# adaLN block: gated sequence mixer followed by top-8 mixture of experts

A Trainium2 kernel in Tile, and a series of changes to it. Each change is traced through the code, then its result is given.

Four batches of 512 tokens pass through a `sequence` generator of four segments: modulation and norm, projections and convolutions, routing with scatter, and combine weights with the shared expert. The segments of neighbouring batches are interleaved, and `behind` adds issue-order edges on one engine while the framework supplies the waits for data. Routing computes a slot for each of the eight chosen experts of a token, and GpSimd scatters token rows into a DRAM table, one table per two batches. `experts` runs matmuls over 64-row own blocks and 128-row overflow blocks, and `combine` gathers the results and sums them with their weights; a `dense` branch runs when the overflow blocks do not suffice. Most temporary tiles of `sequence` come from `own`, which gives each tag one slot per batch parity, so tiles of one tag and parity follow one another in the order of the code.

## The inputs

The reference program's inputs, by name, type and shape:

~~~text
L0_attn_x: float32 [4, 512, 128]
L0_attn_norm_w: float32 [128]
L0_attn_in_w: float32 [512, 128]
L0_attn_in_b: float32 [512]
L0_attn_dwa_k: float32 [256, 1, 4]
L0_attn_dwa_b: float32 [256]
L0_attn_A: float32 [256, 16]
L0_attn_Bm: float32 [16, 256]
L0_attn_sym_k: float32 [256, 1, 9]
L0_attn_sym_b: float32 [256]
L0_attn_pw_w: float32 [256, 256]
L0_attn_pw_b: float32 [256]
L0_attn_ha_w: float32 [128, 256]
L0_attn_ha_b: float32 [128]
L0_attn_hb_w: float32 [128, 256]
L0_attn_hb_b: float32 [128]
L0_attn_fuse_w: float32 [256, 256]
L0_attn_fuse_b: float32 [256]
L0_attn_out_w: float32 [128, 256]
L0_attn_out_b: float32 [128]
L0_ffn_router_w: float32 [160, 128]
L0_ffn_expert_bias: float32 [160]
L0_ffn_w_gate: float32 [160, 64, 128]
L0_ffn_w_down: float32 [160, 128, 64]
L0_ffn_w_gate_shared: float32 [64, 128]
L0_ffn_w_down_shared: float32 [128, 64]
L0_c: float32 [4, 128]
L0_wmod: float32 [128, 768]
~~~

## The kernel

This version passes the check below.

~~~python
from contextlib import ExitStack, nullcontext
import concourse.bass as bass
import concourse.tile as tile
from concourse import mybir
from concourse._compat import with_exitstack
from concourse.bass import ds, ts
from concourse.masks import make_identity
F32 = mybir.dt.float32
BF16 = mybir.dt.bfloat16
I32 = mybir.dt.int32
U32 = mybir.dt.uint32
AF = mybir.ActivationFunctionType
ALU = mybir.AluOpType
AX = mybir.AxisListType
PSUM = bass.MemoryType.PSUM
P = 128
B, L, D = 4, 512, 128
DI, DS, DC = 256, 16, 4
KS = 2 * DC + 1
PAD = KS // 2
E, INTER, TOPK = 160, 64, 8
ROUTED_SCALE = 2.5
BLK = 64
NPAIR = E // 2
NOV = 56
GP = 8
OWN = E * BLK
ROWS = OWN + NOV * P
NGO = NPAIR // GP
NCH, ECH = 4, E // 4
JCH = ECH // 2
NT = L // P
MARK = 2.0**23
VECS = {}
MATS = {}
def _columns(table, widths):
    at = 0
    for name, n in widths:
        table[name] = slice(at, at + n)
        at += n
    return at
NVEC = _columns(
    VECS,
    [
        ("cT", B), ("norm_w", 1), ("in_b", 4), ("dwa_k", 2 * DC), ("dwa_b", 2), ("sym_k", 2 * KS),
        ("sym_b", 2), ("pw_b", 2), ("ha_b", 1), ("hb_b", 1), ("fuse_b", 2),
    ],
)
NMAT = _columns(
    MATS,
    [
        ("out_wT", 2 * D), ("router_wT", E), ("w_gsT", INTER), ("A", 2 * DS), ("BmT", 2 * DS),
        ("in_wT", 2 * DI), ("pw_w", 2 * DI), ("ha_wT", DI), ("hb_wT", DI),
        ("fuse_wT", 2 * DI),
    ],
)
NKEEP = MATS["BmT"].stop
@with_exitstack
def adaln_block(
    ctx: ExitStack, tc: tile.TileContext, x_rows, vecs, wmod, mats, lines, w_gd, w_dsT, w_ov, out_rows
):
    nc = tc.nc
    const = ctx.enter_context(tc.tile_pool(name="const", bufs=1))
    work = ctx.enter_context(tc.tile_pool(name="work", bufs=2))
    moe = ctx.enter_context(tc.tile_pool(name="moe", bufs=2))
    ps_m = [ctx.enter_context(tc.tile_pool(name=f"ps_m{i}", bufs=2, space=PSUM)) for i in range(2)]
    ps_x = ctx.enter_context(tc.tile_pool(name="ps_x", bufs=2, space=PSUM))
    ps_y = ctx.enter_context(tc.tile_pool(name="ps_y", bufs=2, space=PSUM))
    dram = ctx.enter_context(tc.tile_pool(name="dram", bufs=1, space=bass.MemoryType.DRAM))
    def rows_of(t, b):
        return t[ds(b * L, L), :].rearrange("(t p) f -> p t f", t=NT)
    def bank(i, name):
        return ps_m[i % 2].tile([P, 512], F32, tag="a", name=name)
    def tiles(ap):
        return ap.rearrange("p (t f) -> p t f", t=NT)
    def own(b, shape, dtype, tag, name):
        return work.tile(shape, dtype, tag=f"{tag}{b % 2}", name=f"{name}_{b}", bufs=1)
    def resident(g, shape, name):
        return const.tile(shape, F32, tag=f"w{g}", name=name)
    x_sb = [work.tile([P, NT, D], F32, tag="base", name=f"x{b}", bufs=B) for b in range(B)]
    vec = const.tile([P, NVEC], F32, name="vec")
    nc.sync.dma_start(vec, vecs)
    nc.sync.dma_start(x_sb[0], rows_of(x_rows, 0))
    early = resident(NGO - 2, [P, 2 * GP * P], "early")
    zero, silu_t, wmod_sb = early[:, 0 : 4 * D], early[:, ds(4 * D, 4 * D)], early[:, ds(8 * D, 6 * D)]
    nc.scalar.dma_start(wmod_sb, wmod)
    mat0 = resident(NGO - 1, [P, NMAT - NKEEP], "mat0")
    nc.sync.dma_start(mat0, mats[:, ds(NKEEP, NMAT - NKEEP)])
    mat = const.tile([P, NKEEP], F32, name="mat")
    nc.sync.dma_start(mat, mats[:, 0:NKEEP])
    line = own(1, [1, E + D], F32, "low", "line")
    nc.scalar.dma_start(line, lines)
    wds = const.tile([INTER, D], F32, name="wds")
    nc.scalar.dma_start(wds, w_dsT)
    nc.sync.dma_start(x_sb[1], rows_of(x_rows, 1))
    nc.vector.memset(zero, 0.0)
    tables, results = [], []
    for i in range(2):
        t = dram.tile([ROWS, D], F32, tag=f"table{i}", name=f"table{i}")
        tables.append(t)
        t = dram.tile([ROWS, D], F32, tag=f"result{i}", name=f"result{i}")
        results.append(t)
    def clear(i):
        nc.sync.dma_start(
            tables[i].rearrange("(p i r) f -> p i (r f)", p=P, r=4),
            zero.unsqueeze(1).to_broadcast([P, ROWS // P // 4, 4 * D]),
        )
    clear(0)
    for b in range(2, B):
        nc.sync.dma_start(x_sb[b], rows_of(x_rows, b))
    clear(1)
    def v(name, i=0):
        at = VECS[name].start + i
        return vec[:, at : at + 1]
    def m(name):
        at = MATS[name]
        if at.start < NKEEP:
            return mat[:, at]
        return mat0[:, at.start - NKEEP : at.stop - NKEEP]
    ident = const.tile([P, P], F32, name="ident")
    make_identity(nc, ident)
    ones_e = const.tile([P, E], F32, name="ones_e")
    nc.vector.memset(ones_e, 1.0)
    ones = ones_e[0:1, 0:P]
    minus_half = const.tile([P, NT], F32, name="minus_half")
    nc.vector.memset(minus_half, -0.5)
    epsilon = {}
    for eps in (1e-5, 1e-6):
        epsilon[eps] = const.tile([P, 1], F32, tag=f"eps{eps}", name=f"eps{len(epsilon)}")
        nc.vector.memset(epsilon[eps], eps)
    ones16 = const.tile([P, P], BF16, name="ones16")
    nc.vector.memset(ones16, 1.0)
    tri = const.tile([P, P], BF16, name="tri")
    nc.gpsimd.affine_select(
        out=tri, in_=ones16, compare_op=ALU.is_gt, fill=0.0, base=0, pattern=[[1, P]], channel_multiplier=-1
    )
    mark = const.tile([P, P], BF16, name="mark")
    nc.vector.tensor_scalar_mul(mark, ident, MARK)
    i_e = own(1, [P, E], I32, "s", "i_e")
    nc.gpsimd.iota(i_e, pattern=[[1, E]], base=0, channel_multiplier=0)
    i_q = const.tile([P, 1], I32, name="i_q")
    nc.gpsimd.iota(i_q, pattern=[[0, 1]], base=0, channel_multiplier=1)
    key_own = const.tile([P, E], F32, name="key_own")
    nc.vector.tensor_copy(key_own, i_e)
    far = const.tile([P, E], F32, name="far")
    nc.vector.tensor_scalar(far, key_own, -float(BLK), float(OWN - BLK), ALU.mult, ALU.add)
    nc.vector.tensor_scalar_mul(key_own, key_own, 2.0**15 + BLK)
    iota_q = const.tile([P, 1], F32, name="iota_q")
    nc.vector.tensor_copy(iota_q, i_q)
    short = const.tile([1, 2], I32, name="short")
    silu_c = const.tile([P, B], F32, name="silu_c")
    nc.scalar.activation(silu_c, vec[:, VECS["cT"]], AF.Silu)
    silu_t = silu_t.rearrange("p (b c) -> p b c", b=B)
    nc.vector.tensor_copy(silu_t, silu_c.unsqueeze(2).to_broadcast([P, B, P]))
    gb_tok = const.tile([P, B, D], F32, name="gb_tok")
    def away_from_zero(b, g):
        sign = own(b, [P, D], F32, "fm", "sign")
        nc.vector.tensor_scalar(sign, g, 0.0, 2.0, ALU.is_ge, ALU.mult)
        size = own(b, [P, D], F32, "s", "size")
        nc.vector.scalar_tensor_tensor(size, g, -1.0, g, ALU.mult, ALU.max)
        nc.vector.tensor_scalar_max(size, size, 0.25)
        nc.vector.scalar_tensor_tensor(g, sign, -1.0, size, ALU.add, ALU.mult)
    def modulation(b):
        mod = own(b, [P, 5, D], F32, "mod", "mod")
        for i in range(2):
            pm = bank(b, f"pm{b}_{i}")
            nc.tensor.matmul(pm[:, 0 : 3 * D], silu_t[:, b, :], wmod_sb[:, ds(i * 3 * D, 3 * D)], start=True, stop=True)
            n = (3 - i) * D
            nc.scalar.copy(mod[:, ds(3 * i, 3 - i), :].rearrange("p k f -> p (k f)"), pm[:, 0:n])
            if i:
                nc.scalar.copy(gb_tok[:, b, :], pm[:, ds(2 * D, D)])
            nc.vector.tensor_scalar_add(mod[:, 3 * i + 1, :], mod[:, 3 * i + 1, :], 1.0)
            away_from_zero(b, gb_tok[:, b, :] if i else mod[:, 2, :])
        return mod
    def wide(ap):
        return ap.unsqueeze(1).to_broadcast([P, NT, D])
    def inverse_root(early_norm, out, x, scale, eps):
        if early_norm:
            nc.vector.tensor_scalar(out, x, scale, eps, ALU.mult, ALU.add)
            nc.gpsimd.tensor_tensor(out, out, minus_half, ALU.pow)
        else:
            nc.scalar.activation(out, x, AF.Sqrt, bias=epsilon[eps], scale=scale)
            nc.vector.reciprocal(out, out)
    def normed(b, x, name):
        st = own(b, [P, NT, 6], F32, "st", f"st_{name}")
        mv = own(b, [P, NT, 2], F32, "mv", f"mv_{name}")
        with behind(b - 1, "conv") if name == "a" else nullcontext():
            for t in range(NT):
                nc.vector.bn_stats(st[:, t, :], x[:, t, :])
                nc.vector.bn_aggr(mv[:, t, :], st[:, t, :])
        rs = own(b, [P, NT], F32, "rs", f"rs_{name}")
        inverse_root(b == 0 or (b == 1 and name == "a"), rs, mv[:, :, 1], 1.0, 1e-5)
        off = own(b, [P, NT], F32, "off", f"off_{name}")
        nc.vector.scalar_tensor_tensor(off, mv[:, :, 0], -1.0, rs, ALU.mult, ALU.mult)
        u = own(b, [P, NT, D], F32, "u", f"u_{name}")
        for t in range(NT):
            if b == 0 and t % 2 == 0:
                nc.vector.tensor_scalar(
                    u[:, t, :], x[:, t, :], rs[:, t : t + 1], off[:, t : t + 1], ALU.mult, ALU.add
                )
            else:
                nc.scalar.activation(
                    u[:, t, :], x[:, t, :], AF.Identity, bias=off[:, t : t + 1], scale=rs[:, t : t + 1]
                )
        return u
    def keep_warm(n, t):
        pw = ps_x.tile([P, 512], F32, tag="x", name=f"pw_{t.name}")
        for _ in range(n):
            nc.tensor.matmul(pw[:, 0:256], ident, t.rearrange("p t f -> p (t f)")[:, 0:256], start=True, stop=True)
    ready, halves, keep, last = {}, {}, {}, {}
    def behind(b, what):
        return tc.issue_after(last[what, b].ins) if (what, b) in last else nullcontext()
    def behind_first(b, what):
        return behind(0, what) if b == 1 else nullcontext()
    def sequence(b):
        x = x_sb[b]
        with behind(b - 1, "conv"):
            mod = modulation(b)
        u = normed(b, x, "a")
        h = own(b, [P, NT, D], F32, "h", "h")
        nc.vector.tensor_mul(u, u, wide(mod[:, 1, :]))
        last["h", b] = nc.vector.tensor_add(h, u, wide(mod[:, 0, :]))
        if b == 0:
            keep_warm(6, h)
        ssq = own(b, [P, NT], F32, "ssq", "ssq")
        hn = own(b, [P, NT, D], F32, "u", "hn")
        for t in range(NT):
            nc.scalar.activation(hn[:, t, :], h[:, t, :], AF.Square, accum_out=ssq[:, t : t + 1])
        rr = own(b, [P, NT], F32, "rs", "rr")
        inverse_root(b < 2, rr, ssq, 1.0 / D, 1e-6)
        px = bank(b, f"px_h{b}")
        for t in range(NT):
            nc.scalar.activation(hn[:, t, :], h[:, t, :], AF.Copy, scale=rr[:, t : t + 1])
            nc.tensor.transpose(px[:, ts(t, P)], hn[:, t, :], ident)
        hf = own(b, [P, L], F32, "fm", "hf")
        nc.scalar.copy(hf, px)
        yield
        val = own(b, [P, 2, L + 2 * PAD], F32, "val", "val")
        nc.vector.memset(val[:, :, 0:PAD], 0.0)
        nc.vector.memset(val[:, :, PAD + L :], 0.0)
        low = own(b, [P, L], F32, "low", "low")
        nc.vector.memset(low[:, 0:2], 0.0)
        nc.vector.memset(low[:, L - 2 : L], 0.0)
        def spare(pool, tag, name):
            return pool.tile([P, 512], F32, tag=tag, name=name) if b < 2 else bank(b, name)
        def project(ph, o):
            nc.tensor.matmul(ph, in_wn[:, ts(o, P)], hf, start=True, stop=True)
            return ph
        gate = own(b, [P, 2, L], F32, "gate", "gate")
        with behind(b - 1, "out"):
            for c in (1, 0):
                ph = project(bank(b, f"ph{b}_{2 + c}"), 2 + c)
                nc.scalar.activation(val[:, c, PAD : PAD + L], ph, AF.Identity, bias=v("in_b", 2 + c))
        with behind_first(b, "rank"):
            for o in range(2):
                ph = project(spare(ps_x, "x", f"ph{b}_{o}"), o)
                nc.scalar.activation(gate[:, o, :], ph, AF.Sigmoid, bias=v("in_b", o))
        out_bg = own(b, [P, D], F32, "out_bg", "out_bg")
        nc.vector.tensor_mul(out_bg, out_bt, mod[:, 2, :])
        nc.vector.tensor_mul(h, h, wide(mod[:, 2, :]))
        out_wg = own(b, [P, 2, D], F32, "out_wg", "out_wg")
        nc.vector.tensor_mul(out_wg, out_wT, mod[:, 2, :].unsqueeze(1).to_broadcast([P, 2, D]))
        s = own(b, [P, 2, L], F32, "s", "s")
        pu = bank(b, f"pu{b}")
        with behind_first(b, "turned"):
            for c in range(2):
                nc.tensor.matmul(pu, taps[:, c, :], val[:, c, PAD : PAD + L], start=(c == 0), stop=(c == 1))
        for k in range(DC):
            at, to, n = ds(32 * k, 32), max(0, 1 - k), L - abs(k - 1)
            with behind_first(b, "prob"):
                nc.scalar.copy(low[at, to : to + n], pu[at, to + k - 1 : to + k - 1 + n])
        pc = spare(ps_y, "y", f"pc{b}")
        for k in range(KS):
            with behind_first(b, "turned" if k < 3 else "logits0" if k < 5 else "logits1"):
                nc.tensor.matmul(pc, dia[:, k, :], val[:, 0, k : k + L], start=(k == 0), stop=(k == KS - 1))
        with behind(b - 1, "h2"):
            nc.vector.tensor_scalar(s[:, 1, :], val[:, 1, 0:L], v("sym_k", KS), v("sym_b", 1), ALU.mult, ALU.add)
        for k in range(1, KS):
            with behind(b - 1, "h2" if k < 3 else "slots"):
                last["conv", b] = nc.vector.scalar_tensor_tensor(
                    s[:, 1, :], val[:, 1, k : k + L], v("sym_k", KS + k), s[:, 1, :], ALU.mult, ALU.add
                )
        nc.scalar.activation(s[:, 1, :], s[:, 1, :], AF.Silu)
        last["silu", b] = nc.scalar.activation(s[:, 0, :], pc, AF.Silu, bias=v("sym_b", 0))
        nc.vector.tensor_add(h, h, x)
        nc.vector.tensor_add(h, h, wide(out_bg))
        for o in range(2):
            py = bank(b, f"py{b}_{o}")
            with behind_first(b, "rank"):
                nc.tensor.matmul(py, w_low[:, ts(o, P)], low, start=True, stop=False)
            for c in (1, 0):
                nc.tensor.matmul(py, w_sym[:, c, ts(o, P)], s[:, c, :], start=False, stop=(c == 0))
            nc.vector.scalar_tensor_tensor(
                gate[:, o, :], py, bias_y[:, o : o + 1], gate[:, o, :], ALU.add, ALU.mult
            )
        po = tiles(bank(b, f"po{b}"))
        for t in range(NT):
            for c in range(2):
                last["out", b] = nc.tensor.matmul(
                    po[:, t, :], gate[:, c, ts(t, P)], out_wg[:, c, :], start=(c == 0), stop=(c == 1)
                )
        yield
        x1 = x
        nc.vector.tensor_add(x1, po, h)
        if b == 0:
            keep_warm(6, x1)
        u = normed(b, x1, "f")
        px = bank(b, f"px_g{b}")
        for t in range(NT):
            last["turned", b] = nc.tensor.transpose(px[:, ts(t, P)], u[:, t, :], ident)
        h2f = own(b, [P, L], F32, "fm", "h2f")
        shift, scale = mod_f[:, b : b + 1], mod_f[:, B + b : B + b + 1]
        if b == 0:
            nc.vector.tensor_scalar(h2f[:, 0 : L // 2], px[:, 0 : L // 2], scale, shift, ALU.mult, ALU.add)
            nc.scalar.activation(h2f[:, L // 2 :], px[:, L // 2 :], AF.Identity, bias=shift, scale=scale)
        else:
            nc.scalar.activation(h2f, px, AF.Identity, bias=shift, scale=scale)
        prob = own(b, [P, NT, E], F32, "s", "prob")
        for half in range(2):
            pl = bank(b, f"pl{b}_{half}")
            for i in range(2):
                t = 2 * half + i
                for part in range(3):
                    nc.tensor.matmul(
                        pl[:, ts(i, E)], ones16[0:1, :], bias_r[:, part, :], start=(part == 0), stop=False
                    )
                last[f"logits{half}", b] = nc.tensor.matmul(
                    pl[:, ts(i, E)], h2f[:, ts(t, P)], m("router_wT"), start=False, stop=True
                )
            last["prob", b] = nc.scalar.activation(
                prob[:, ds(2 * half, 2), :], pl[:, 0 : 2 * E].rearrange("p (i e) -> p i e", i=2), AF.Sigmoid
            )
        top = own(b, [P, NT, TOPK], F32, "top", "top")
        repl = own(b, [P, NT, E], F32, "gate", "repl")
        chosen = own(b, [P, NT, E], BF16, "out_wg", "chosen")
        for half in range(2):
            for t in (2 * half, 2 * half + 1):
                nc.vector.max(out=top[:, t, :], in_=prob[:, t, :])
                nc.vector.match_replace(
                    out=repl[:, t, :], in_to_replace=top[:, t, :], in_values=prob[:, t, :], imm_value=-1.0
                )
            at = ds(2 * half, 2)
            nc.vector.tensor_scalar(chosen[:, at, :], repl[:, at, :], 0.0, None, ALU.is_lt)
        h2 = own(b, [P, NT, D], F32, "h2", "h2")
        nc.vector.tensor_mul(u, u, wide(mod[:, 4, :]))
        last["h2", b] = nc.vector.tensor_add(h2, u, wide(mod[:, 3, :]))
        pn = bank(b, f"pn{b}")
        for t in range(NT):
            nc.tensor.matmul(pn[:, 0:E], ones16, chosen[:, t, :], start=(t == 0), stop=(t == NT - 1))
        n = pn[:, 0:E]
        ranks = own(b, [P, 6, E], F32, "val", "ranks")
        new, away = ranks[:, 4, :].bitcast(I32), ranks[:, 5 - b % 2, :]
        cum = ranks[:, 5, :] if b % 2 else own(b, [P, E], F32, "cum", "cum")
        if b % 2 == 0:
            nc.vector.tensor_single_scalar(new, n, P - 1.0 - BLK, ALU.add)
        else:
            was = halves[b // 2]
            nc.vector.scalar_tensor_tensor(new, n, P - 1.0 - BLK, was["cap"], ALU.add, ALU.subtract)
        nc.vector.tensor_single_scalar(new, new, 7, ALU.logical_shift_right)
        nc.vector.tensor_tensor_scan(
            cum, ones_e, new, 0.0 if b % 2 == 0 else was["cum"][:, E - 1 : E], ALU.mult, ALU.add
        )
        nc.vector.tensor_sub(away, cum, new)
        if b % 2:
            nc.vector.tensor_sub(away, away, was["new"])
        nc.vector.scalar_tensor_tensor(away, away, float(P), far, ALU.mult, ALU.add)
        if b % 2:
            nc.vector.tensor_sub(away, away, was["moved"])
        key_at = key_own if b % 2 == 0 else was["key"]
        keys = own(b, [P, NT, TOPK], F32, "keys", "keys")
        k2 = ranks[:, 0:4, :].rearrange("p (h i) e -> p h i e", h=2)
        for half in range(2):
            pr = spare(ps_y, "y", f"pr{b}_{half}")
            for i in range(2):
                t = 2 * half + i
                for q in range(t + 1):
                    nc.tensor.matmul(
                        pr[:, ts(i, E)], tri if q == t else ones16, chosen[:, q, :],
                        start=(q == 0), stop=False,
                    )
                last["rank", b] = nc.tensor.matmul(pr[:, ts(i, E)], mark, chosen[:, t, :], start=False, stop=True)
            rank = pr[:, 0 : 2 * E].rearrange("p (i e) -> p i e", i=2)
            k1 = k2[:, half, :, :]
            def both(ap):
                return ap.unsqueeze(1).to_broadcast([P, 2, E])
            if b % 2 == 0:
                nc.vector.scalar_tensor_tensor(k1, rank, MARK + BLK, both(away), ALU.is_ge, ALU.mult)
            else:
                nc.vector.scalar_tensor_tensor(k1, rank, -MARK - BLK, both(was["cap"]), ALU.add, ALU.is_ge)
                nc.vector.tensor_mul(k1, k1, both(away))
            nc.vector.tensor_add(k1, k1, rank)
            nc.vector.tensor_add(k1, k1, both(key_at))
            for i in range(2):
                nc.vector.max(out=keys[:, 2 * half + i, :], in_=k1[:, i, :])
        ikey = own(b, [P, NT, TOPK], I32, "ikey", "ikey")
        nc.vector.tensor_copy(ikey, keys)
        slot_in = own(b, [P, NT, TOPK], U32, "slot_in", "slot_in")
        last["slots", b] = nc.vector.tensor_single_scalar(slot_in, ikey.bitcast(U32), 0x7FFF, ALU.bitwise_and)
        for t in range(NT):
            for k in range(TOPK):
                ins = nc.gpsimd.indirect_dma_start(
                    out=tables[b // 2], out_offset=bass.IndirectOffsetOnAxis(ap=slot_in[:, t, k : k + 1], axis=0),
                    in_=h2[:, t, :], in_offset=None, bounds_check=ROWS - 1, oob_is_err=False,
                ).ins
                tc.declare_no_dep(ins, group=f"dispatch{b // 2}", reason="different rows")
                tc.add_to_no_dep_group(f"dispatch{b // 2}", ins)
        with behind(b, "slots"):
            if b % 2 == 0:
                newf = own(b, [P, E], F32, "newf", "newf")
                nc.vector.tensor_copy(newf, new)
                moved = own(b, [P, E], F32, "moved", "moved")
                nc.vector.scalar_tensor_tensor(moved, newf, 1.0, away, ALU.is_ge, ALU.mult)
                cap = own(b, [P, E], F32, "cap", "cap")
                nc.vector.scalar_tensor_tensor(cap, newf, float(P), n, ALU.mult, ALU.subtract)
                key1 = own(b, [P, E], F32, "key1", "key1")
                nc.vector.tensor_add(key1, key_own, moved)
                nc.vector.tensor_add(key1, key1, n)
                halves[b // 2] = {"cap": cap, "cum": cum, "new": newf, "moved": moved, "key": key1}
            else:
                junk = ranks[0:NOV, 0, :]
                eo = own(b, [NOV, 2], F32, "eo", "eo")
                for i, c in enumerate((was["cum"], cum)):
                    nc.vector.scalar_tensor_tensor(
                        junk, c[0:NOV, :], iota_q[0:NOV], ones_e[0:NOV, :], ALU.is_le, ALU.mult,
                        accum_out=eo[:, i : i + 1],
                    )
                nc.vector.scalar_tensor_tensor(eo[:, 0:1], eo[:, 0:1], float(E), eo[:, 0:1], ALU.is_lt, ALU.mult)
                nc.vector.tensor_add(eo[:, 0:1], eo[:, 0:1], eo[:, 1:2])
                peo = bank(b, f"peo{b}")
                nc.tensor.matmul(peo[0:1, 0:NOV], eo[:, 0:1], ident[0:NOV, 0:NOV], start=True, stop=True)
                eo_row = work.tile([1, NOV], I32, tag="eo_row", name=f"eo_row{b}", bufs=2)
                nc.vector.tensor_scalar_min(eo_row, peo[0:1, 0:NOV], float(E - 1))
                nc.vector.tensor_single_scalar(
                    short[:, b // 2 : b // 2 + 1], cum[0:1, E - 1 : E], float(NOV), ALU.is_gt
                )
                halves[b // 2]["eo_row"] = eo_row
        yield
        with behind(b + 1, "conv"):
            row = work.tile([P, NT, TOPK], U32, tag="row", name=f"row{b}", bufs=B)
            nc.vector.tensor_scalar_min(row, slot_in, ROWS - 1.0)
            bits = work.tile([P, 3, NT, TOPK], U32, tag="bits", name=f"bits{b}", bufs=1)
            nc.vector.tensor_scalar(bits[:, 0], row, 7, 7, ALU.logical_shift_right, ALU.bitwise_and)
            nc.vector.tensor_scalar(bits[:, 1], row, 7, 6, ALU.bitwise_and, ALU.logical_shift_left)
            nc.vector.tensor_scalar(bits[:, 2], row, 0x40, 3, ALU.bitwise_and, ALU.logical_shift_left)
            nc.vector.tensor_single_scalar(row, row, 0xFC38, ALU.bitwise_and)
            for i in range(3):
                nc.vector.tensor_tensor(row, row, bits[:, i], ALU.bitwise_or)
            ek = own(b, [P, NT, TOPK], I32, "ek", "ek")
            nc.vector.tensor_scalar(ek, ikey, 15, 0xFF, ALU.logical_shift_right, ALU.bitwise_and)
            idx = own(b, [P, NT, TOPK], U32, "idx", "idx")
            for t in range(NT):
                nc.vector.max_index(out=idx[:, t, :], in_max=top[:, t, :], in_values=prob[:, t, :])
            hit = own(b, [P, NT, TOPK, TOPK], F32, "val", "hit")
            def square(ap, axis):
                return ap.unsqueeze(axis).to_broadcast([P, NT, TOPK, TOPK])
            nc.vector.tensor_tensor(hit, square(ek, 3), square(idx, 2), ALU.is_equal)
            nc.vector.tensor_mul(hit, hit, square(top, 2))
            wk = work.tile([P, NT, TOPK], F32, tag="wk", name=f"wk{b}", bufs=B)
            nc.vector.tensor_reduce(wk, hit, AX.X, ALU.add)
            tot = own(b, [P, NT], F32, "tot", "tot")
            nc.vector.tensor_reduce(tot, top, AX.X, ALU.add)
            nc.vector.tensor_scalar_add(tot, tot, 1e-9)
            nc.vector.reciprocal(tot, tot)
            nc.vector.tensor_scalar_mul(tot, tot, ROUTED_SCALE)
            nc.vector.tensor_mul(wk, wk, tot.unsqueeze(2).to_broadcast([P, NT, TOPK]))
        ph = bank(b, f"phs{b}")
        with behind(b, "rank"):
            nc.tensor.matmul(ph[0:INTER, :], m("w_gsT"), h2f, start=True, stop=True)
        hs = own(b, [INTER, L], F32, "u", "hs")
        nc.scalar.activation(hs, ph[0:INTER, :], AF.Silu)
        pt = tiles(bank(b, f"psh{b}"))
        for t in range(NT):
            nc.tensor.matmul(pt[:, t, :], hs[:, ts(t, P)], wds, start=True, stop=True)
        shared = own(b, [P, NT, D], F32, "h", "shared")
        with behind(b + 1, "conv"):
            nc.vector.tensor_mul(shared, pt, wide(gb_tok[:, b, :]))
            nc.vector.tensor_add(x1, x1, shared)
        for name, t in (("h2", h2f), ("prob", prob)):
            kept = dram.tile(list(t.shape), F32, tag=f"{name}_kept{b}", name=f"{name}_kept{b}")
            with behind(b + 1, "silu"):
                nc.scalar.dma_start(kept, t)
            keep[name, b] = kept
        ready[b] = (row, wk, x1)
        yield
    def weights(g):
        w = resident(g, [P, GP, 2, P], f"w_g{g}")
        nc.sync.dma_start(w, w_gd[g, :, :].rearrange("p (j k i) -> p j k i", j=GP, k=2))
        return w
    def experts(s):
        table, result, eo_row = tables[s], results[s], halves[s]["eo_row"]
        def rows(t, g):
            return t[ds(g * GP * P, GP * P), :].rearrange("(p j) f -> p j f", j=GP)
        def turned(g):
            xg = moe.tile([P, GP, D], F32, tag="xg", name=f"xg{s}_{g}")
            nc.sync.dma_start(xg, rows(table, g))
            xs = moe.tile([P, GP, P], F32, tag="xs", name=f"xs{s}_{g}")
            for half in range(2):
                px = tiles(bank(0, f"px{s}_{g}_{half}"))
                for c in range(4):
                    nc.tensor.transpose(px[:, c, :], xg[:, 4 * half + c, :], ident)
                (nc.scalar.copy if s else nc.vector.tensor_copy)(xs[:, ds(4 * half, 4), :], px)
            return xs
        def outputs(g):
            if s and g % 2:
                return [tiles(bank(1, f"py{s}_{g}_{k}")) for k in range(2)]
            return [ps_y.tile([P, 4, D], F32, tag="y", name=f"py{s}_{g}_{k}") for k in range(2)]
        def store_rows(g, at, py):
            yg = moe.tile([P, GP, D], F32, tag="yg", name=f"yg{s}_{g}")
            nc.scalar.copy(at(yg, 0), py[0])
            (nc.scalar.copy if s else nc.vector.tensor_copy)(at(yg, 1), py[1])
            nc.scalar.dma_start(rows(result, g), yg)
        def own_blocks(g):
            w = w_pairs[g]
            xs = turned(g)
            ph = ps_x.tile([P, GP, BLK], F32, tag="x", name=f"ph{s}_{g}")
            for j in range(GP):
                for r in range(2):
                    nc.tensor.matmul(
                        ph[ds((r ^ (j & 1)) * INTER, INTER), j, :], w[:, j, 0, ds(r * INTER, INTER)],
                        xs[:, :, ds(16 * j + 8 * r, 8)], start=True, stop=True,
                    )
            h = moe.tile([P, GP, BLK], F32, tag="ho", name=f"h{s}_{g}")
            nc.scalar.activation(h, ph, AF.Silu)
            py = outputs(g)
            for j in range(GP):
                for r in range(2):
                    at = ds((r ^ (j & 1)) * INTER, INTER)
                    nc.tensor.matmul(
                        py[j & 1][ds(r * BLK, BLK), j // 2, :], h[at, j, :], w[at, j, 1, :], start=True, stop=True
                    )
            store_rows(g, lambda t, k: t[:, k::2, :], py)
        def overflow_blocks(g):
            ow = moe.tile([P, 4, 2, D + INTER], F32, tag="ow", name=f"ow{s}_{g}", bufs=2)
            with tc.manual_schedule(engines={mybir.EngineType.SP}):
                _, es = nc.values_load_multi_w_load_instructions(
                    eo_row[0:1, ts(g, GP)], engines=(mybir.EngineType.SP,), min_val=0, max_val=E - 1,
                    skip_runtime_bounds_check_because="a count of experts, at most E - 1 by a min",
                )
                for q in range(GP):
                    r, c = q // 4, q % 4
                    nc.sync.dma_start(
                        ow[:, c, r, :],
                        w_ov[ds(es[q], 1), :, ds(r * D, D + INTER)].rearrange("e p k -> p (e k)"),
                    )
            g += NGO
            xs = turned(g)
            ph = ps_x.tile([P, 4, P], F32, tag="x", name=f"ph{s}_{g}")
            for c in range(4):
                for r in range(2):
                    nc.tensor.matmul(
                        ph[ds(r * INTER, INTER), c, :], ow[:, c, r, ds((1 - r) * D, INTER)],
                        xs[:, :, ts(4 * r + c, 16)].rearrange("f i (k q) -> f k i q", k=2), start=True, stop=True,
                    )
            h = moe.tile([P, 4, P], F32, tag="ho", name=f"h{s}_{g}")
            nc.scalar.activation(h, ph, AF.Silu)
            py = outputs(g)
            for c in range(4):
                for r in range(2):
                    at = ds(r * INTER, INTER)
                    nc.tensor.matmul(py[r][:, c, :], h[at, c, :], ow[at, c, r, ds(r * INTER, D)], start=True, stop=True)
            store_rows(g, lambda t, r: t[:, ds(4 * r, 4), :], py)
        for g in range(NGO):
            own_blocks(g)
            if g >= NGO - NOV // GP:
                overflow_blocks(g - NGO + NOV // GP)
    def combine(b):
        slot, wk, base = ready[b]
        out_sb = own(b, [P, NT, D], F32, "u" if b < 2 else "h", "out_sb")
        for t in range(NT):
            yk = own(t, [P, TOPK, D], F32, "s" if t < 2 else "gate", f"yk{b}_{t}")
            for k in range(TOPK):
                nc.gpsimd.indirect_dma_start(
                    out=yk[:, k, :], out_offset=None, in_=results[b // 2],
                    in_offset=bass.IndirectOffsetOnAxis(ap=slot[:, t, k : k + 1], axis=0),
                )
            acc = out_sb[:, t, :]
            nc.vector.tensor_scalar_mul(acc, yk[:, 0, :], wk[:, t, 0:1])
            for k in range(1, TOPK):
                nc.vector.scalar_tensor_tensor(acc, yk[:, k, :], wk[:, t, k : k + 1], acc, ALU.mult, ALU.add)
            nc.vector.tensor_mul(acc, acc, gb_tok[:, b, :])
            nc.vector.tensor_add(acc, acc, base[:, t, :])
        return out_sb
    def dense(b):
        h2f = own(0, [P, L], F32, "fm", f"h2_d{b}")
        prob = own(0, [P, NT, E], F32, "val", f"prob_d{b}")
        for name, t in (("h2", h2f), ("prob", prob)):
            nc.sync.dma_start(t, keep[name, b])
        comb = own(1, [P, NT, E], F32, "val", f"comb_d{b}")
        tot = own(0, [P, NT], F32, "tot", f"tot_d{b}")
        for t in range(NT):
            top = own(0, [P, TOPK], F32, "top", f"top_d{b}_{t}")
            nc.vector.max(out=top, in_=prob[:, t, :])
            nc.vector.match_replace(
                out=comb[:, t, :], in_to_replace=top, in_values=prob[:, t, :], imm_value=-1.0
            )
            nc.vector.tensor_reduce(tot[:, t : t + 1], top, AX.X, ALU.add)
        nc.vector.scalar_tensor_tensor(comb, comb, 0.0, prob, ALU.is_lt, ALU.mult)
        nc.vector.tensor_scalar_add(tot, tot, 1e-9)
        nc.vector.reciprocal(tot, tot)
        nc.vector.tensor_scalar_mul(tot, tot, ROUTED_SCALE)
        nc.vector.tensor_mul(comb, comb, tot.unsqueeze(2).to_broadcast([P, NT, E]))
        parts = own(0, [P, NT, NCH, 3, ECH], BF16, "s", f"parts_d{b}")
        comb4 = comb.rearrange("p t (c e) -> p t c e", c=NCH)
        for part in range(3):
            nc.vector.tensor_copy(parts[:, :, :, part, :], comb4)
            if part < 2:
                nc.vector.tensor_sub(comb4, comb4, parts[:, :, :, part, :])
        combT = own(0, [3 * ECH, NCH, L], BF16, "gate", f"combT_d{b}")
        for c in range(NCH):
            pt = ps_m[0].tile([P, L], BF16, tag="a", name=f"pt_d{b}_{c}")
            for t in range(NT):
                nc.tensor.transpose(
                    pt[0 : 3 * ECH, ts(t, P)], parts[:, t, c, :, :].rearrange("p k e -> p (k e)"), ident16
                )
            nc.vector.tensor_copy(combT[:, c, :], pt[0 : 3 * ECH, :])
        acc = ps_x.tile([P, 512], F32, tag="x", name=f"acc_d{b}")
        for j in range(NPAIR):
            w = w_pairs[j // GP]
            ph = bank(1, f"ph_d{b}_{j}")
            for r in range(2):
                at = ds((r ^ (j & 1)) * INTER, INTER)
                nc.tensor.matmul(ph[at, :], w[:, j % GP, 0, ds(r * INTER, INTER)], h2f, start=True, stop=True)
            pb = ps_y.tile([P, 512], F32, tag="y", name=f"pb_d{b}_{j}")
            nc.tensor.matmul(pb, sel[:, j % JCH, :], combT[:, j // JCH, :], start=True, stop=True)
            hs = moe.tile([P, L], F32, tag="xs", name=f"hs_d{b}_{j}")
            nc.scalar.activation(hs, ph, AF.Silu)
            nc.vector.tensor_mul(hs, hs, pb)
            nc.tensor.matmul(acc, w[:, j % GP, 1, :], hs, start=(j == 0), stop=(j == NPAIR - 1))
        res = own(0, [P, L], F32, "u", f"res_d{b}")
        nc.vector.tensor_copy(res, acc)
        pt = tiles(bank(0, f"pr_d{b}"))
        for t in range(NT):
            nc.tensor.transpose(pt[:, t, :], res[:, ts(t, P)], ident)
        out_sb = own(0, [P, NT, D], F32, "h", f"out_d{b}")
        nc.vector.tensor_mul(out_sb, pt, wide(gb_tok[:, b, :]))
        nc.vector.tensor_add(out_sb, out_sb, ready[b][2])
        nc.sync.dma_start(rows_of(out_rows, b), out_sb)
    parts = [sequence(b) for b in range(B)]
    w_pairs = [weights(g) for g in range(NGO - 2)]
    next(parts[0])
    pm = bank(1, "pm_f")
    for i in range(2):
        nc.tensor.matmul(pm[:, ds(i * B, B)], wmod_sb[:, ds((3 + i) * D, D)], silu_c, start=True, stop=True)
    mod_f = const.tile([P, 2 * B], F32, name="mod_f")
    nc.vector.tensor_copy(mod_f, pm[:, 0 : 2 * B])
    nc.vector.tensor_scalar_add(mod_f[:, B:], mod_f[:, B:], 1.0)
    BmT = m("BmT").rearrange("p (c s) -> p c s", c=2)
    A = m("A").rearrange("p (c s) -> p c s", c=2)
    pw_w = m("pw_w").rearrange("p (c d) -> p c d", c=2)
    ha_wT = m("ha_wT").rearrange("p (c f) -> p c f", c=2)
    hb_wT = m("hb_wT").rearrange("p (c f) -> p c f", c=2)
    fuse_wT = m("fuse_wT").rearrange("p (c o) -> p c o", c=2)
    out_wT = m("out_wT").rearrange("p (c o) -> p c o", c=2)
    bias_r = const.tile([1, 3, E], BF16, name="bias_r")
    for part in range(3):
        nc.vector.tensor_copy(bias_r[:, part, :], line[:, 0:E])
        if part < 2:
            nc.vector.tensor_sub(line[:, 0:E], line[:, 0:E], bias_r[:, part, :])
    pf = bank(1, "pf0")
    nc.tensor.matmul(pf[:, 0:D], ones, line[:, E : E + D], start=True, stop=True)
    out_bt = const.tile([P, D], F32, name="out_bt")
    nc.vector.tensor_copy(out_bt, pf[:, 0:D])
    in_wn = const.tile([P, 2 * DI], F32, name="in_wn")
    nc.vector.tensor_scalar_mul(in_wn, m("in_wT"), v("norm_w"))
    taps = const.tile([P, 2, P], F32, name="taps")
    nc.vector.memset(taps, 0.0)
    for c in range(2):
        for k in range(DC):
            nc.vector.tensor_scalar_mul(taps[:, c, ds(32 * k, DS)], A[:, c, :], v("dwa_k", c * DC + k))
    dia = const.tile([P, KS, P], F32, name="dia")
    for k in range(KS):
        nc.vector.tensor_scalar_mul(dia[:, k, :], ident, v("sym_k", k))
    with behind(0, "h"):
        pf = bank(1, "pf")
        for c in range(2):
            nc.tensor.matmul(pf[:, 0:DS], ha_wT[:, c, :], BmT[:, c, :], start=(c == 0), stop=(c == 1))
        g1 = own(1, [P, DC, 32], F32, "h", "g1")
        nc.vector.memset(g1, 0.0)
        nc.vector.tensor_copy(g1[:, :, 0:DS], pf[:, 0:DS].unsqueeze(1).to_broadcast([P, DC, DS]))
        pf = bank(1, "pf2")
        for c in range(2):
            nc.tensor.matmul(pf[:, 0:DI], hb_wT[:, c, :], pw_w[:, c, :], start=(c == 0), stop=(c == 1))
        hpw = own(1, [P, DI], F32, "gate", "hpw")
        nc.vector.tensor_copy(hpw, pf[:, 0:DI])
        pf = bank(1, "pf3")
        for c in range(2):
            nc.tensor.matmul(pf[:, 0:1], hb_wT[:, c, :], v("pw_b", c), start=(c == 0), stop=(c == 1))
        bias_b = const.tile([P, 1], F32, name="bias_b")
        nc.vector.tensor_add(bias_b, pf[:, 0:1], v("hb_b"))
        pf = bank(1, "pf4")
        nc.tensor.matmul(pf[:, 0:DI], g1.rearrange("p k s -> p (k s)"), fuse_wT[:, 0, :], start=True, stop=True)
        w_low = const.tile([P, DI], F32, name="w_low")
        nc.vector.tensor_copy(w_low, pf[:, 0:DI])
        w_sym = const.tile([P, 2, DI], F32, name="w_sym")
        for c in range(2):
            pf = bank(1, f"pf5_{c}")
            nc.tensor.matmul(pf[:, 0:DI], hpw[:, ts(c, P)], fuse_wT[:, 1, :], start=True, stop=True)
            nc.vector.tensor_copy(w_sym[:, c, :], pf[:, 0:DI])
        pf = bank(1, "pf7")
        for c in range(2):
            nc.tensor.matmul(pf[0:DS, 0:1], A[:, c, :], v("dwa_b", c), start=(c == 0), stop=(c == 1))
        bias_l = const.tile([DS, 1], F32, name="bias_l")
        nc.vector.tensor_copy(bias_l, pf[0:DS, 0:1])
        bias_y = const.tile([P, 2], F32, name="bias_y")
        for c in range(2):
            pf = bank(1, f"pf6_{c}")
            nc.tensor.matmul(pf[:, 0:1], fuse_wT[:, 0, ts(c, P)], v("ha_b"), start=True, stop=False)
            nc.tensor.matmul(pf[:, 0:1], w_low[0:DS, ts(c, P)], bias_l, start=False, stop=False)
            nc.tensor.matmul(pf[:, 0:1], fuse_wT[:, 1, ts(c, P)], bias_b, start=False, stop=True)
            nc.vector.tensor_add(bias_y[:, c : c + 1], pf[:, 0:1], v("fuse_b", c))
    for b in range(B):
        if b:
            next(parts[b])
        next(parts[b])
        if b:
            next(parts[b - 1])
        next(parts[b])
    next(parts[B - 1])
    w_pairs += [weights(g) for g in (NGO - 2, NGO - 1)]
    experts(0)
    outs = [combine(b) for b in range(2)]
    experts(1)
    outs += [combine(b) for b in range(2, B)]
    for b in range(B):
        nc.sync.dma_start(rows_of(out_rows, b), outs[b])
    flags = [nc.values_load(short[0:1, s : s + 1], min_val=0, max_val=1) for s in range(2)]
    with tc.If(flags[0] + flags[1] > 0):
        ident16 = own(1, [P, P], BF16, "u", "ident16")
        nc.vector.tensor_copy(ident16, ident)
        sel = moe.tile([3 * ECH, JCH, P], BF16, tag="ow", name="sel", bufs=2)
        nc.gpsimd.memset(sel, 0.0)
        sel4 = sel.rearrange("p (j k) (e r) -> p j k e r", k=2, e=2)
        for part in range(3):
            for odd in range(2):
                at = sel4[:, :, odd, :, :]
                nc.gpsimd.affine_select(
                    out=at, in_=at, compare_op=ALU.not_equal, fill=1.0, base=-part * ECH - 3 * odd,
                    pattern=[[-4, JCH // 2], [1 if odd else -1, 2], [0, INTER]], channel_multiplier=1,
                )
        for b in range(B):
            dense(b)
def kernel(**inputs):
    import numpy as np
    import concourse.bacc as bacc
    from concourse.bass_utils import run_bass_kernel_spmd
    a = {k[3:].removeprefix("attn_").removeprefix("ffn_"): np.asarray(v) for k, v in inputs.items()}
    def col(v, n):
        return v.reshape(n, P, -1).transpose(1, 0, 2).reshape(P, -1)
    vec = {
        "cT": a["c"].T, "norm_w": col(a["norm_w"], 1), "in_b": col(a["in_b"], 4),
        "dwa_k": col(a["dwa_k"], 2), "dwa_b": col(a["dwa_b"], 2), "sym_k": col(a["sym_k"], 2),
        "sym_b": col(a["sym_b"], 2), "pw_b": col(a["pw_b"], 2), "ha_b": col(a["ha_b"], 1),
        "hb_b": col(a["hb_b"], 1), "fuse_b": col(a["fuse_b"], 2),
    }
    mats = {
        "in_wT": a["in_w"].T, "A": col(a["A"], 2), "BmT": col(a["Bm"].T, 2), "pw_w": col(a["pw_w"], 2),
        "ha_wT": col(a["ha_w"].T, 2), "hb_wT": col(a["hb_w"].T, 2), "fuse_wT": col(a["fuse_w"].T, 2),
        "out_wT": col(a["out_w"].T, 2), "router_wT": a["router_w"].T, "w_gsT": a["w_gate_shared"].T,
    }
    w_g, w_d = a["w_gate"].transpose(0, 2, 1), a["w_down"].transpose(0, 2, 1)
    w_gd = np.stack([w_g.reshape(NPAIR, 2, D, INTER).transpose(0, 2, 1, 3).reshape(NPAIR, P, P),
                     w_d.reshape(NPAIR, P, D)], axis=2)
    w_gd[1::2, :, 1, :] = w_gd[1::2, :, 1, :].reshape(-1, 2, INTER, D)[:, ::-1].reshape(-1, P, D)
    w_d2 = np.tile(w_d, (1, 2, 1))
    arrays = {
        "x": a["x"].reshape(B * L, D),
        "vecs": np.concatenate([vec[k] for k in VECS], axis=1),
        "wmod": a["wmod"],
        "mats": np.concatenate([mats[k] for k in MATS], axis=1),
        "lines": np.concatenate([a["expert_bias"], a["out_b"]])[None, :],
        "w_gd": w_gd.reshape(NGO, GP, P, 2 * P).transpose(0, 2, 1, 3).reshape(NGO, P, GP * 2 * P),
        "w_dsT": a["w_down_shared"].T,
        "w_ov": np.concatenate([w_d2, w_g, w_d2], axis=2),
    }
    arrays = {f"in_{k}": np.ascontiguousarray(v) for k, v in arrays.items()}
    nc = bacc.Bacc("TRN2", target_bir_lowering=False, num_devices=1)
    args = [
        nc.dram_tensor(k, v.shape, mybir.dt.from_np(v.dtype), kind="ExternalInput").ap()
        for k, v in arrays.items()
    ]
    args.append(nc.dram_tensor("out", (B * L, D), F32, kind="ExternalOutput").ap())
    with tile.TileContext(nc, schedule_with_timeline_sim=True) as tc:
        adaln_block(tc, *args)
    r = run_bass_kernel_spmd(nc, [arrays], core_ids=[0])
    return np.asarray(r.results[0]["out"]).reshape(B, L, D)
~~~

## The check

Each version is built for the chip and then run in the instruction-level simulator with its race detector on. The run must end, and the outputs must be finite and agree with the reference within bounds. A version can fail by a data race (a PSUM bank conflict among them), a semaphore race, a deadlock, NaN or inf, wrong values, a read of memory that it has not written, or a refusal by the build. The simulator fills memory that was never written with NaN and refuses most reads of bytes that still belong to an earlier tile. Tile gives a tile its slot at its first write; tiles of one tag take their slots in the order in which the code first writes them, while other ready work may be reordered; a deadlock over slots is found when the kernel is built.

## Change 1, to the kernel above

~~~diff
--- before.py
+++ after.py
@@ -273,10 +273,10 @@
         for k in range(KS):
             with behind_first(b, "turned" if k < 3 else "logits0" if k < 5 else "logits1"):
                 nc.tensor.matmul(pc, dia[:, k, :], val[:, 0, k : k + L], start=(k == 0), stop=(k == KS - 1))
-        with behind(b - 1, "h2"):
+        with behind_first(b, "h2"):
             nc.vector.tensor_scalar(s[:, 1, :], val[:, 1, 0:L], v("sym_k", KS), v("sym_b", 1), ALU.mult, ALU.add)
         for k in range(1, KS):
-            with behind(b - 1, "h2" if k < 3 else "slots"):
+            with behind_first(b, "h2" if k < 3 else "slots"):
                 last["conv", b] = nc.vector.scalar_tensor_tensor(
                     s[:, 1, :], val[:, 1, k : k + L], v("sym_k", KS + k), s[:, 1, :], ALU.mult, ALU.add
                 )
@@ -286,8 +286,7 @@
         nc.vector.tensor_add(h, h, wide(out_bg))
         for o in range(2):
             py = bank(b, f"py{b}_{o}")
-            with behind_first(b, "rank"):
-                nc.tensor.matmul(py, w_low[:, ts(o, P)], low, start=True, stop=False)
+            nc.tensor.matmul(py, w_low[:, ts(o, P)], low, start=True, stop=False)
             for c in (1, 0):
                 nc.tensor.matmul(py, w_sym[:, c, ts(o, P)], s[:, c, :], start=False, stop=(c == 0))
             nc.vector.scalar_tensor_tensor(
@@ -348,9 +347,8 @@
         for t in range(NT):
             nc.tensor.matmul(pn[:, 0:E], ones16, chosen[:, t, :], start=(t == 0), stop=(t == NT - 1))
         n = pn[:, 0:E]
-        ranks = own(b, [P, 6, E], F32, "val", "ranks")
-        new, away = ranks[:, 4, :].bitcast(I32), ranks[:, 5 - b % 2, :]
-        cum = ranks[:, 5, :] if b % 2 else own(b, [P, E], F32, "cum", "cum")
+        counts = own(b, [P, 3, E], F32, "low", "counts")
+        new, cum, away = counts[:, 0, :].bitcast(I32), counts[:, 1, :], counts[:, 2, :]
         if b % 2 == 0:
             nc.vector.tensor_single_scalar(new, n, P - 1.0 - BLK, ALU.add)
         else:
@@ -368,7 +366,7 @@
             nc.vector.tensor_sub(away, away, was["moved"])
         key_at = key_own if b % 2 == 0 else was["key"]
         keys = own(b, [P, NT, TOPK], F32, "keys", "keys")
-        k2 = ranks[:, 0:4, :].rearrange("p (h i) e -> p h i e", h=2)
+        k2 = own(b, [P, 2, 2, E], F32, "val", "k2")
         for half in range(2):
             pr = spare(ps_y, "y", f"pr{b}_{half}")
             for i in range(2):
@@ -417,7 +415,7 @@
                 nc.vector.tensor_add(key1, key1, n)
                 halves[b // 2] = {"cap": cap, "cum": cum, "new": newf, "moved": moved, "key": key1}
             else:
-                junk = ranks[0:NOV, 0, :]
+                junk = own(b, [NOV, E], F32, "val", "junk")
                 eo = own(b, [NOV, 2], F32, "eo", "eo")
                 for i, c in enumerate((was["cum"], cum)):
                     nc.vector.scalar_tensor_tensor(
@@ -438,7 +436,7 @@
         with behind(b + 1, "conv"):
             row = work.tile([P, NT, TOPK], U32, tag="row", name=f"row{b}", bufs=B)
             nc.vector.tensor_scalar_min(row, slot_in, ROWS - 1.0)
-            bits = work.tile([P, 3, NT, TOPK], U32, tag="bits", name=f"bits{b}", bufs=1)
+            bits = own(b, [P, 3, NT, TOPK], U32, "bits", "bits")
             nc.vector.tensor_scalar(bits[:, 0], row, 7, 7, ALU.logical_shift_right, ALU.bitwise_and)
             nc.vector.tensor_scalar(bits[:, 1], row, 7, 6, ALU.bitwise_and, ALU.logical_shift_left)
             nc.vector.tensor_scalar(bits[:, 2], row, 0x40, 3, ALU.bitwise_and, ALU.logical_shift_left)
@@ -464,8 +462,7 @@
             nc.vector.tensor_scalar_mul(tot, tot, ROUTED_SCALE)
             nc.vector.tensor_mul(wk, wk, tot.unsqueeze(2).to_broadcast([P, NT, TOPK]))
         ph = bank(b, f"phs{b}")
-        with behind(b, "rank"):
-            nc.tensor.matmul(ph[0:INTER, :], m("w_gsT"), h2f, start=True, stop=True)
+        nc.tensor.matmul(ph[0:INTER, :], m("w_gsT"), h2f, start=True, stop=True)
         hs = own(b, [INTER, L], F32, "u", "hs")
         nc.scalar.activation(hs, ph[0:INTER, :], AF.Silu)
         pt = tiles(bank(b, f"psh{b}"))
~~~

The routing counts move into a `counts` tile under `low`, `k2` and `junk` become separate `val` tiles, `bits` gets a slot per batch parity, and several issue-order edges are dropped or limited to batch 1. Two things are to be checked: whether each `val` and `low` slot can be released before its next tile's first write, and whether `was["cum"]` stays intact until the odd batch's last read.

`val` takes 4,160 bytes, `k2` 2,560, `junk` 640 and `hit` 1,024. Every reader of `val` feeds `py` through `low` or `s`, and `chosen` and `rank` descend from `py`, so those reads precede the first `k2` write. That write reads `rank` and, for an even batch, `away`, for an odd batch `was["cap"]`; `away` lies in `counts` and `cap` under a tag of its own, both outside the `val` slot. `junk` is computed from the two `cum` planes, `hit` from `ek` and `idx`. No first writer needs its predecessor in the slot. In `low`, `counts` (1,920 of 2,048 bytes) likewise follows the `py` matmuls. Both tags turn over.

`was["cum"]` is plane 1 of the even batch's `counts`, in `low0`. Batch 1 writes its own plane in `low1` and reads the even one as the scan's initial value and in `enumerate((was["cum"], cum))`. The next tile of `low0` is batch 2's `low`, traced after those reads, and the slot is released only after them.

The dropped edges carried issue order only; operand dependencies remain. A second `bits` slot adds 384 bytes and the vanished `cum0` tag returns 640, so the pools shrink.

Verdict: it passes the check.

Result: the version passed the check.

## Change 2, on top of change 1

~~~diff
--- before.py
+++ after.py
@@ -273,10 +273,10 @@
         for k in range(KS):
             with behind_first(b, "turned" if k < 3 else "logits0" if k < 5 else "logits1"):
                 nc.tensor.matmul(pc, dia[:, k, :], val[:, 0, k : k + L], start=(k == 0), stop=(k == KS - 1))
-        with behind_first(b, "h2"):
+        with behind(b - 1, "h2"):
             nc.vector.tensor_scalar(s[:, 1, :], val[:, 1, 0:L], v("sym_k", KS), v("sym_b", 1), ALU.mult, ALU.add)
         for k in range(1, KS):
-            with behind_first(b, "h2" if k < 3 else "slots"):
+            with behind(b - 1, "h2" if k < 3 else "slots"):
                 last["conv", b] = nc.vector.scalar_tensor_tensor(
                     s[:, 1, :], val[:, 1, k : k + L], v("sym_k", KS + k), s[:, 1, :], ALU.mult, ALU.add
                 )
~~~

The convolution steps on `s[:, 1, :]` are again queued behind the previous batch's `h2` and `slots` instructions for every batch after the first. Two things are to be checked: whether the `conv` edges and those that `behind(b + 1, "conv")` adds form no cycle, and whether the `low` slot holding `counts` is freed for a later batch's `low` without waiting on that batch's convolution.

For each batch b after the first, three steps on `s[:, 1, :]` get an edge to `last["h2", b - 1]` and six to `last["slots", b - 1]`. Both targets sit in the earlier batch's third segment, which is traced first. The `row`, `bits` and `hit` work of batch b - 1 is queued behind conv b. Batch b's own `slots` needs conv b through `py`, `x1` and `chosen`. The order is slots 0, conv 1, then `hit` 0 and slots 1, conv 2, then `hit` 1 and slots 2, conv 3. Slot waits agree with it: batch 2's `val` waits for `hit` 0, which follows conv 1. Every edge points forward, so no cycle exists.

`counts` of batch 0 sits in `low0`. Its last readers are batch 0's `k1`, `newf` and `moved`, then batch 1's scan and `junk` loop, which is queued behind slots 1. All are third-segment work; the instructions under `behind(b + 1, "conv")` read `slot_in`, `ikey`, `top`, `prob`, `pt`, `gb_tok`, `x1` and what they write themselves, never `counts`. Batch 2's `low` therefore gets `low0` without waiting for conv 2, and batch 3's gets `low1` the same way after batch 1's third segment.

Verdict: it passes the check.

Result: the version passed the check.

## Change 3, to the kernel above

~~~diff
--- before.py
+++ after.py
@@ -396,12 +396,17 @@
         nc.vector.tensor_copy(ikey, keys)
         slot_in = own(b, [P, NT, TOPK], U32, "slot_in", "slot_in")
         last["slots", b] = nc.vector.tensor_single_scalar(slot_in, ikey.bitcast(U32), 0x7FFF, ALU.bitwise_and)
+        pick = own(b, [P, NT, TOPK], U32, "keys", "pick")
         for t in range(NT):
             for k in range(TOPK):
-                ins = nc.gpsimd.indirect_dma_start(
-                    out=tables[b // 2], out_offset=bass.IndirectOffsetOnAxis(ap=slot_in[:, t, k : k + 1], axis=0),
+                at = pick[:, t, k : k + 1]
+                with behind(b, "scatter"):
+                    last["pick", b] = nc.gpsimd.tensor_copy(at, slot_in[:, t, k : k + 1])
+                last["scatter", b] = nc.gpsimd.indirect_dma_start(
+                    out=tables[b // 2], out_offset=bass.IndirectOffsetOnAxis(ap=at, axis=0),
                     in_=h2[:, t, :], in_offset=None, bounds_check=ROWS - 1, oob_is_err=False,
-                ).ins
+                )
+                ins = last["scatter", b].ins
                 tc.declare_no_dep(ins, group=f"dispatch{b // 2}", reason="different rows")
                 tc.add_to_no_dep_group(f"dispatch{b // 2}", ins)
         with behind(b, "slots"):
@@ -438,7 +443,7 @@
         with behind(b + 1, "conv"):
             row = work.tile([P, NT, TOPK], U32, tag="row", name=f"row{b}", bufs=B)
             nc.vector.tensor_scalar_min(row, slot_in, ROWS - 1.0)
-            bits = work.tile([P, 3, NT, TOPK], U32, tag="bits", name=f"bits{b}", bufs=1)
+            bits = own(b, [P, 3, NT, TOPK], U32, "bits", "bits")
             nc.vector.tensor_scalar(bits[:, 0], row, 7, 7, ALU.logical_shift_right, ALU.bitwise_and)
             nc.vector.tensor_scalar(bits[:, 1], row, 7, 6, ALU.bitwise_and, ALU.logical_shift_left)
             nc.vector.tensor_scalar(bits[:, 2], row, 0x40, 3, ALU.bitwise_and, ALU.logical_shift_left)
@@ -566,17 +571,24 @@
     def combine(b):
         slot, wk, base = ready[b]
         out_sb = own(b, [P, NT, D], F32, "u" if b < 2 else "h", "out_sb")
+        pick = own(b, [P, NT, TOPK], U32, "keys", "pick_y")
         for t in range(NT):
             yk = own(t, [P, TOPK, D], F32, "s" if t < 2 else "gate", f"yk{b}_{t}")
+            acc = out_sb[:, t, :]
             for k in range(TOPK):
-                nc.gpsimd.indirect_dma_start(
+                at = slot[:, t, k : k + 1]
+                if b < 2:
+                    at = pick[:, t, k : k + 1]
+                    with behind(b, "fetch"):
+                        last["pick_y", b] = nc.gpsimd.tensor_copy(at, slot[:, t, k : k + 1])
+                last["fetch", b] = nc.gpsimd.indirect_dma_start(
                     out=yk[:, k, :], out_offset=None, in_=results[b // 2],
-                    in_offset=bass.IndirectOffsetOnAxis(ap=slot[:, t, k : k + 1], axis=0),
-                )
-            acc = out_sb[:, t, :]
-            nc.vector.tensor_scalar_mul(acc, yk[:, 0, :], wk[:, t, 0:1])
-            for k in range(1, TOPK):
-                nc.vector.scalar_tensor_tensor(acc, yk[:, k, :], wk[:, t, k : k + 1], acc, ALU.mult, ALU.add)
+                    in_offset=bass.IndirectOffsetOnAxis(ap=at, axis=0),
+                )
+                if k == 0:
+                    nc.vector.tensor_scalar_mul(acc, yk[:, 0, :], wk[:, t, 0:1])
+                else:
+                    nc.vector.scalar_tensor_tensor(acc, yk[:, k, :], wk[:, t, k : k + 1], acc, ALU.mult, ALU.add)
             nc.vector.tensor_mul(acc, acc, gb_tok[:, b, :])
             nc.vector.tensor_add(acc, acc, base[:, t, :])
         return out_sb
~~~

Scatter offsets, and gather offsets for the first two batches, are copied column by column on GpSimd into `keys`-tagged tiles before each indirect DMA; `combine` accumulates inside its gather loop, and `bits` is split by batch parity. Two things are to be checked: whether each indirect DMA reads its `pick` column after that column's copy lands, and whether `keys`, `pick` and `pick_y` can succeed one another in their slots.

Each copy writes `pick[:, t, k : k + 1]` and the following DMA names the same `at`, a tracked read after write; the no-dependency group holds only the scatters. The 32 columns are distinct, so no copy overwrites an offset in use. `keys` is last read by `nc.vector.tensor_copy(ikey, keys)`, from which `slot_in` and the first `pick` write descend. `pick` ends with its scatters, and `pick_y`, written for batches 0 and 1 only, comes after them in code order. All three take 128 bytes. Both places hold.

Space decides. `bits` holds 3·4·8·4 = 384 bytes per partition, and `own` gives it two tags, `bits0` and `bits1`, of one slot each. Padded to 32 bytes, `const` takes 102,624: ten `w{g}` slots of 8,192 and 20,704 more. `work` grows from 69,216 to 69,600.

`moe` has two slots each of `xg`, `xs`, `yg` (4,096), `ho` (2,048) and `ow` (6,144), together 40,960. The sum is 213,184. The Trainium skill's page "SBUF — State Buffer" leaves at most 208 KiB, 212,992 bytes, beside the descriptor scratch, so `moe` does not fit.

Verdict: the build refuses it.

Result: the version was refused by the build.

~~~text
ValueError: Not enough space for pool "moe" with 40 kb per partition, max_allocated=0 in MemoryType.SB. There was 39.65625 kb per partition left
  Pool allocated at kernel.py:65
  line 795, in kernel: adaln_block(tc, *args)
~~~

## Change 4, on top of change 1

~~~diff
--- before.py
+++ after.py
@@ -436,7 +436,7 @@
         with behind(b + 1, "conv"):
             row = work.tile([P, NT, TOPK], U32, tag="row", name=f"row{b}", bufs=B)
             nc.vector.tensor_scalar_min(row, slot_in, ROWS - 1.0)
-            bits = own(b, [P, 3, NT, TOPK], U32, "bits", "bits")
+            bits = work.tile([P, 3, NT, TOPK], U32, tag="bits", name=f"bits{b}", bufs=1)
             nc.vector.tensor_scalar(bits[:, 0], row, 7, 7, ALU.logical_shift_right, ALU.bitwise_and)
             nc.vector.tensor_scalar(bits[:, 1], row, 7, 6, ALU.bitwise_and, ALU.logical_shift_left)
             nc.vector.tensor_scalar(bits[:, 2], row, 0x40, 3, ALU.bitwise_and, ALU.logical_shift_left)
~~~

The `bits` tile, which had one slot per batch parity, becomes a single-slot tile shared by all four batches. Two things are to be checked: whether every read of one batch's `bits` can finish before the next batch's first write to it, and whether the edges from `behind(b + 1, "conv")` let the `bits` tiles be written in code order without a cycle.

`bits` is written by three `nc.vector.tensor_scalar` instructions that read `row`, and it is read by the three `ALU.bitwise_or` instructions that follow. Nothing after them touches it; `wk` and `hit` are built from `ek`, `idx` and `top`. With `bufs=1` the next batch's first write to `bits` waits for those three reads. They need only `row` and `bits` of their own batch, and `row` keeps `bufs=B`, four slots. The reads can therefore finish without the later tile.

The fourth segments are traced for batches 0, 1, 2, 3 in that order. `bits` 0 is queued behind conv 1, `bits` 1 behind conv 2 and `bits` 2 behind conv 3; for batch 3 no `("conv", 4)` exists, so its block has no edge. A convolution reads `val`, `vec` and `s`, never `bits`. Batch 2's `val` waits for `hit` 0, which follows conv 1, and batch 3's waits for `hit` 1, which follows conv 2. Batch 3's `row` reads `slot_in`, which descends from conv 3. Each wait thus leads to earlier work, and the order `bits` 0, 1, 2, 3 closes no circle. The tag also shrinks by 384 bytes.

Verdict: it passes the check.

Result: the version passed the check.

## Change 5, to the kernel above

~~~diff
--- before.py
+++ after.py
@@ -368,7 +368,7 @@
             nc.vector.tensor_sub(away, away, was["moved"])
         key_at = key_own if b % 2 == 0 else was["key"]
         keys = own(b, [P, NT, TOPK], F32, "keys", "keys")
-        k2 = ranks[:, 0:4, :].rearrange("p (h i) e -> p h i e", h=2)
+        k2 = own(b, [P, 2, 2, E], F32, "val", "k2")
         for half in range(2):
             pr = spare(ps_y, "y", f"pr{b}_{half}")
             for i in range(2):
@@ -396,12 +396,17 @@
         nc.vector.tensor_copy(ikey, keys)
         slot_in = own(b, [P, NT, TOPK], U32, "slot_in", "slot_in")
         last["slots", b] = nc.vector.tensor_single_scalar(slot_in, ikey.bitcast(U32), 0x7FFF, ALU.bitwise_and)
+        pick = own(b, [P, NT, TOPK], U32, "keys", "pick")
         for t in range(NT):
             for k in range(TOPK):
-                ins = nc.gpsimd.indirect_dma_start(
-                    out=tables[b // 2], out_offset=bass.IndirectOffsetOnAxis(ap=slot_in[:, t, k : k + 1], axis=0),
+                at = pick[:, t, k : k + 1]
+                with behind(b, "scatter"):
+                    last["pick", b] = nc.gpsimd.tensor_copy(at, slot_in[:, t, k : k + 1])
+                last["scatter", b] = nc.gpsimd.indirect_dma_start(
+                    out=tables[b // 2], out_offset=bass.IndirectOffsetOnAxis(ap=at, axis=0),
                     in_=h2[:, t, :], in_offset=None, bounds_check=ROWS - 1, oob_is_err=False,
-                ).ins
+                )
+                ins = last["scatter", b].ins
                 tc.declare_no_dep(ins, group=f"dispatch{b // 2}", reason="different rows")
                 tc.add_to_no_dep_group(f"dispatch{b // 2}", ins)
         with behind(b, "slots"):
@@ -566,17 +571,24 @@
     def combine(b):
         slot, wk, base = ready[b]
         out_sb = own(b, [P, NT, D], F32, "u" if b < 2 else "h", "out_sb")
+        pick = own(b, [P, NT, TOPK], U32, "keys", "pick_y")
         for t in range(NT):
             yk = own(t, [P, TOPK, D], F32, "s" if t < 2 else "gate", f"yk{b}_{t}")
+            acc = out_sb[:, t, :]
             for k in range(TOPK):
-                nc.gpsimd.indirect_dma_start(
+                at = slot[:, t, k : k + 1]
+                if b < 2:
+                    at = pick[:, t, k : k + 1]
+                    with behind(b, "fetch"):
+                        last["pick_y", b] = nc.gpsimd.tensor_copy(at, slot[:, t, k : k + 1])
+                last["fetch", b] = nc.gpsimd.indirect_dma_start(
                     out=yk[:, k, :], out_offset=None, in_=results[b // 2],
-                    in_offset=bass.IndirectOffsetOnAxis(ap=slot[:, t, k : k + 1], axis=0),
-                )
-            acc = out_sb[:, t, :]
-            nc.vector.tensor_scalar_mul(acc, yk[:, 0, :], wk[:, t, 0:1])
-            for k in range(1, TOPK):
-                nc.vector.scalar_tensor_tensor(acc, yk[:, k, :], wk[:, t, k : k + 1], acc, ALU.mult, ALU.add)
+                    in_offset=bass.IndirectOffsetOnAxis(ap=at, axis=0),
+                )
+                if k == 0:
+                    nc.vector.tensor_scalar_mul(acc, yk[:, 0, :], wk[:, t, 0:1])
+                else:
+                    nc.vector.scalar_tensor_tensor(acc, yk[:, k, :], wk[:, t, k : k + 1], acc, ALU.mult, ALU.add)
             nc.vector.tensor_mul(acc, acc, gb_tok[:, b, :])
             nc.vector.tensor_add(acc, acc, base[:, t, :])
         return out_sb
~~~

`k2` becomes its own `val` tile beside `ranks`, and indirect-DMA offsets are copied on GpSimd into `keys`-tagged `pick` and `pick_y` tiles, with accumulation moved into the gather loop. Two things are to be checked: whether each indirect DMA reads its offset column after the copy lands, and whether `ranks` can give up its `val` slot before the first write of `k2`.

Each GpSimd copy writes one column of `pick` or `pick_y`, and the indirect DMA after it takes that same column as `at`. This is a tracked read after write, so the DMA waits for the copy. The no-dependency group contains only scatters, which use different rows, and no two copies share a column. The offsets are sound.

`ranks` and `k2` both come from `own(b, ..., "val", ...)`; for batch 0 that is tag `val0` with one slot. `ranks` takes the slot at its first write, into plane 4 through `new`. Later `away`, which is `ranks[:, 5, :]` for an even batch, is filled. The first write of `k2` is `nc.vector.scalar_tensor_tensor(k1, rank, MARK + BLK, both(away), ALU.is_ge, ALU.mult)`, and it reads `away`.

That instruction cannot start until `k2` has `val0`. The slot comes free only when every accessor of `ranks` has finished, and this instruction is one of them; the `newf` and `moved` reads are still due as well. One slot, one holder, and the waiter is the holder's own reader: the circle is closed. `keys`, the scatters and the later batches stall behind it, so scheduling deadlocks.

Verdict: it deadlocks.

Result: the version deadlocked.

~~~text
DeadlockException: Deadlock detected!
Tile w_g8_1980 (needed by I-1981, InstDMACopy from kernel.py::492) is waiting for a slot of tag 'w8' of pool 'const' (bufs=1); all of that tag's slots are held by early_85.
Tile k2_0_469 (needed by I-476, InstTensorScalarPtr from kernel.py::387) is waiting for a slot of tag 'val0' of pool 'work' (bufs=1); all of that tag's slots are held by ranks_0_461.
Tile pc1_735 (needed by I-736, InstMatmult from kernel.py::275) is waiting for a slot of tag 'y' of pool 'ps_y' (bufs=2); all of that tag's slots are held by pr0_0_470, pr0_1_481.
Tile pm2_0_1073 (needed by I-1074, InstMatmult from kernel.py::167) is waiting for a slot of tag 'a' of pool 'ps_m0' (bufs=2); all of that tag's slots are held by pn0_456, psh0_809.
[cut]
~~~
